# A change to a kernel

A Trainium2 kernel in raw Bass. Each change is traced through the code before it is run; then its result is given, and at the end why.

## The inputs

The reference program's inputs, by name, type and shape:

~~~text
L0_attn_x: float32 [32, 256, 128]
L0_attn_wq: float32 [128, 1024]
L0_attn_wk_down: float32 [128, 64]
L0_attn_wv_down: float32 [128, 64]
L0_attn_wk_up: float32 [32, 128]
L0_attn_wv_up: float32 [32, 128]
L0_attn_wo: float32 [1024, 128]
L0_ffn_switch_w: float32 [128, 8]
L0_ffn_switch_b: float32 [8]
L0_ffn_w1: float32 [8, 128, 512]
L0_ffn_b1: float32 [8, 512]
L0_ffn_w2: float32 [8, 512, 128]
L0_ffn_b2: float32 [8, 128]
L1_attn_w_qkv: float32 [384, 128]
L1_attn_w_out: float32 [128, 128]
L1_attn_b_out: float32 [128]
L1_ffn_w_gate: int32 [384, 128]
L1_ffn_w_up: int32 [384, 128]
L1_ffn_w_down: int32 [128, 384]
L2_attn_ln_gamma: float32 [128]
L2_attn_ln_beta: float32 [128]
L2_attn_W_in: float32 [128, 512]
L2_attn_b_in: float32 [512]
L2_attn_conv_w: float32 [256, 3]
L2_attn_conv_b: float32 [256]
L2_attn_W_delta: float32 [256, 256]
L2_attn_b_delta: float32 [256]
L2_attn_W_out: float32 [256, 128]
L2_attn_b_out: float32 [128]
L2_ffn_W1: float32 [8, 512, 128]
L2_ffn_b1: float32 [8, 512]
L2_ffn_W2: float32 [8, 128, 512]
L2_ffn_b2: float32 [8, 128]
L3_attn_w_in: float32 [256, 128]
L3_attn_b_in: float32 [256]
L3_attn_w_a: float32 [128, 1, 32]
L3_attn_b_a: float32 [128]
L3_attn_w_b: float32 [128, 1, 32]
L3_attn_b_b: float32 [128]
L3_attn_w_out: float32 [128, 256]
L3_attn_b_out: float32 [128]
L3_ffn_wqkv: float32 [2, 128, 1536]
L3_ffn_q_scale: float32 [2, 64]
L3_ffn_k_scale: float32 [2, 64]
L3_ffn_wo: float32 [2, 512, 128]
L3_ffn_ln_g: float32 [2, 128]
L3_ffn_ln_b: float32 [2, 128]
L3_ffn_w1: float32 [2, 128, 682]
L3_ffn_b1: float32 [2, 682]
L3_ffn_w2: float32 [2, 341, 128]
L3_ffn_b2: float32 [2, 128]
~~~

## The kernel

This version passes the check below. Parts that the changes do not touch are left out, as marked.

~~~python
import itertools
from contextlib import ExitStack
from dataclasses import dataclass
import numpy as np
import concourse.bass as bass
from concourse import mybir
F32 = mybir.dt.float32
I32 = mybir.dt.int32
U32 = mybir.dt.uint32
BF16 = mybir.dt.bfloat16
ALU = mybir.AluOpType
ACT = mybir.ActivationFunctionType
AX = mybir.AxisListType
P = 128
B, T = 32, 256
# ... lines 16 to 22 left out
HEADS, N_KV, LAT = 8, 2, 32
# ... lines 24 to 36 left out
        self.inc = (sem, by)
    def at(self, i, n=0):
        first = self.base + (n + 1) * self.by
        return (self.sem, i * (self.per * self.by) + first)
# ... lines 41 to 53 left out
COMPUTE = [
    "mean", "centered", "squared", "variance", "deviation", "logged", "scaled", "normed", "copied",
    "projected", "freed_act", "freed_dve", "scores", "masked", "rowmax", "exps", "turned", "lead_sb", "turned_sb",
    "mixed", "rowsum", "widened", "attended", "table", "sumsq", "rnorm", "straight", "crossed", "rotated", "unit",
# ... lines 58 to 60 left out
    "spread", "spread_sb", "q_ps", "q_sb", "k_ps", "k_sb", "v_ps", "v_sb", "o_ps", "o_sb",
# ... lines 62 to 99 left out
        ps = ctx.enter_context(nc.psum_tensor("banks", [P, 8, C], F32))
# ... lines 101 to 124 left out
def carve(area, *shapes):
    views, at = [], 0
    for shape in shapes:
        size = int(np.prod(shape))
        names = "abc"[:len(shape)]
        views.append(area[:, at:at + size].rearrange(f"p ({' '.join(names)}) -> p {' '.join(names)}",
                                                     **dict(zip(names[1:], shape[1:]))))
# ... lines 132 to 134 left out
    S = STEPS
# ... lines 136 to 138 left out
def bank(ps, n, *shape):
# ... lines 140 to 144 left out
    return v.rearrange(f"p ({' '.join(names)}) -> p {' '.join(names)}", **dict(zip(names[1:], shape[1:])))
def start(nc, m, a):
    S = STEPS
    with nc.Block() as block:
        @block.sync
        def _(sp):
            for k in range(8):
                at = slice(k * (N // 8), (k + 1) * (N // 8))
# ... lines 153 to 156 left out
        def _(pool):
# ... lines 158 to 167 left out
            for qb in range(2):
                pool.affine_select(out=m["causal"][:, qb, :], in_=m["causal"][:, qb, :], compare_op=ALU.is_ge,
                                   fill=NEG, base=qb * P, pattern=[[-1, T]], channel_multiplier=1)
                last = pool.affine_select(out=m["band"][:, qb, :], in_=m["band"][:, qb, :], compare_op=ALU.is_ge,
                                          fill=NEG, base=qb * P, pattern=[[-1, T]], channel_multiplier=1)
            last.then_inc(S["g1"].sem, 1)
            pool.wait_ge(S["g1"].sem, PRIME + 3)
            for qb in range(2):
                pool.affine_select(out=m["band"][:, qb, :], in_=m["band"][:, qb, :], compare_op=ALU.is_ge,
                                   fill=NEG, base=WINDOW - qb * P, pattern=[[1, T]], channel_multiplier=-1)
# ... lines 178 to 180 left out
def layer_norm(nc, ps, m, src, dst, ahead=(), clear=()):
    S, W = STEPS, 4
# ... lines 183 to 242 left out
def shift_in(pool, dst, src, i, u, width, free, parts=2, first=None):
    S = STEPS
# ... lines 245 to 248 left out
        at = (i * (parts * width) + u * width if first is None else first) + b * T
        pool.tensor_copy(dst[0:64, b, :], src[0:64, bass.ds(at, T)])
        last = pool.tensor_copy(dst[64:128, b, 1:T], src[64:128, bass.ds(at, T - 1)])
    last.then_inc(*S["copied"].inc)
# ... lines 253 to 293 left out
def first_norm(nc, ps, m, a, r, w, rows, sorted_x):
    S, R = STEPS, ROUNDS * 2
    with ExitStack() as mem:
        buf = on_chip(nc, mem)
        xc, sq, sd = buf("ln_xc", P, 4, C), buf("ln_sq", P, 4, C), buf("ln_sd", P, 2, C)
        both, sb, zeros = buf("ident_switch", P, P + EXPERTS), buf("switch_b", P, EXPERTS), buf("zero_rows", P, 8, P)
# ... lines 300 to 306 left out
        def tokens(c):
            return slice(c * C, (c + 1) * C)
        def tile_bank(c, k):
            return 4 + 2 * (c % 2) + k // 2, (k % 2) * (P + EXPERTS)
        with Stage(R, mean=1, centered=1, squared=1, variance=1, logged=1, deviation=1, normed=1, turned=1, turned_sb=1,
# ... lines 312 to 328 left out
            def _(pe):
                pe.wait_ge(S["g5"].sem, S["g5"].base + 1)
                for c in range(R + 4):
# ... lines 332 to 343 left out
                    if c >= 4:
# ... lines 345 to 351 left out
                        mm.then_inc(*S["turned"].inc)
            @block.scalar
            def _(act):
                act.preload_act_table_set("natural_log_exp_and_others")
                for c in range(R + 2):
                    if c < R:
                        act.wait_ge(*S["centered"].at(c, 0))
                        act.wait_ge(*S["variance"].at(c, -4))
                        act.activation(sq[:, c % 4], xc[:, c % 4], ACT.Square).then_inc(*S["squared"].inc)
                    if c >= 2:
                        act.wait_ge(*S["variance"].at(c, -2))
                        act.wait_ge(*S["normed"].at(c, -4))
                        act.activation(sd[:, c % 2], ps[:, 2 + c % 2], ACT.Ln, bias=m["eps"][:, 0:1])\
                            .then_inc(*S["logged"].inc)
                        act.wait_ge(*S["logged"].at(c, -2))
                        act.activation(sd[:, c % 2], sd[:, c % 2], ACT.Exp, scale=-0.5).then_inc(*S["deviation"].inc)
            @block.vector
            def _(dve):
                for c in range(R + 5):
                    if c < R:
                        dve.wait_ge(*S["mean"].at(c, 0))
                        dve.wait_ge(*S["normed"].at(c, -4))
                        dve.tensor_tensor(xc[:, c % 4], m["x"][:, tokens(c)], ps[:, c % 2], ALU.subtract)\
                            .then_inc(*S["centered"].inc)
                    if 5 <= c:
                        n = c - 5
                        b, _ = tile_bank(n, 0)
                        got = ps[:, b:b + 2, 0:2 * (P + EXPERTS)].rearrange("p b (k d) -> p b k d", k=2)
                        dve.wait_ge(*S["turned"].at(n, 0))
                        if n == 0:
                            dve.wait_ge(*early_in)
                        dve.tensor_copy(rows[:, 4 * n:4 * n + 4].rearrange("p (b k) d -> p b k d", b=2), got[:, :, :, 0:P])\
                            .then_inc(*S["turned_sb"].inc)
                        dve.tensor_tensor(r["lg"][:, 4 * n:4 * n + 4].rearrange("p (b k) e -> p b k e", b=2), got[:, :, :, P:],
                                          sb[:].unsqueeze(1).unsqueeze(1).to_broadcast([P, 2, 2, EXPERTS]), ALU.add)\
                            .then_inc(*S["v1"].inc)
                    if 2 <= c < R + 2:
                        dve.wait_ge(*S["deviation"].at(c, -2))
                        dve.tensor_tensor(m["xn"][:, tokens(c - 2)], xc[:, (c - 2) % 4], sd[:, c % 2], ALU.mult)\
                            .then_inc(*S["normed"].inc)
        S["g5"].base += 1
        S["loaded"].base += 16 * (len(early) + len(later) + TILES // 8 + 1)
        with Stage(1, prep=1, prep_sb=1), nc.Block() as block:
            @block.tensor
            def _(pe):
                for h in range(HEADS):
                    pe.matmul(ps[:, 0, h * LAT:(h + 1) * LAT], wqt[:, h], wkut[:], start=True, stop=True)
                for h in range(HEADS):
                    mm = pe.matmul(ps[32 * (h % 4):32 * (h % 4) + 32, 1, (h // 4) * P:(h // 4 + 1) * P], wvut[:],
                                   wo[:, h], start=True, stop=True)
                mm.then_inc(*S["prep"].inc)
            @block.vector
            def _(dve):
                low, high, causal = slice(0, 64), slice(64, P), m["causal"]
                dve.tensor_scalar(w["hide"][low, 0], causal[low, 0, 0:P], -1e30, None, ALU.max)
                dve.tensor_scalar(w["hide"][low, 1], causal[low, 1, 64:64 + P], -1e30, None, ALU.max)
                dve.tensor_scalar(w["hide"][high, 0], causal[high, 0, 64:64 + P], -1e30, None, ALU.max)
                dve.tensor_scalar(w["hide"][high, 1], causal[high, 0, 0:P], -1e30, None, ALU.max)
                dve.tensor_copy(w["one"][:], m["ident"][:])
                for c in range(2):
                    dve.tensor_copy(w["wk"][:, c], wkd[:, c * LAT:(c + 1) * LAT].unsqueeze(1).to_broadcast([P, 4, LAT]))
                dve.wait_ge(*S["prep"].at(0, 0))
                dve.tensor_scalar(w["wq"][:].rearrange("p c l -> p (c l)"), ps[:, 0, 0:2 * P], float(P) ** -0.5, None,
                                  ALU.mult)
                dve.tensor_copy(w["wv"][:], bank(ps, 1, 2, P)).then_inc(*S["prep_sb"].inc)
def latent_attention(nc, ps, m, w, first_pair, pairs, move, weights):
    S = STEPS
    W = 3 * P
    with ExitStack() as mem:
        buf = on_chip(nc, mem)
        wq, wk, wv, wvd, hide, one = (w[n] for n in ("wq", "wk", "wv", "wvd", "hide", "one"))
        xf = buf("xf", P, 2, T)
        qt, kt, v = buf("qt", P, 2, 2, T), buf("kt", P, 2, 2, T), buf("v_tok", P, 2, 2, N_KV * LAT)
        pr, nm, pt = buf("probs", P, 2, 4, W), buf("minus_max", P, 2, 2, 2, 2), buf("probs_t", P, 2, 4, W)
        sums, rs = buf("row_sums", P, 2, 2, HEADS), buf("inv_sums", P, 2, HEADS)
        wide = buf("inv_wide", P, 2, HEADS * LAT)
        rt, ot = buf("inv_spread", P, 2 * T), buf("ot", P, 2, T)
        def here(i, n, per):
            return there(i, n, per, pairs)
        def blocks(x, g, t):
# ... lines 432 to 438 stand in the diff
            for r in range(4):
                rows = slice(32 * r, 32 * r + 32)
                pe.matmul(ps[:, r, P:W], qt[rows, u, c, P:T], kt[rows, u, c, :], start=True, stop=False)
            for r in range(4):
                rows = slice(32 * r, 32 * r + 32)
                pe.matmul(ps[:, r, 0:P], qt[rows, u, c, 0:P], kt[rows, u, c, 0:P], start=False, stop=False)
            for s in range(2):
                for e in range(2):
                    rows = slice(64 * e, 64 * e + 64)
                    for h in range(2):
                        mm = pe.matmul(bank(ps, 2 * s + e, 3, P)[64 * h:64 * h + 64, ::2], one[rows, rows],
# ... lines 450 to 457 stand in the diff
                pe.wait_ge(*S["turned_sb"].at(i, 2 * (g - 1) + t))
            for k in range(4):
                mm = pe.transpose(ps[:, 4 + (g + t) % 2, k * P:(k + 1) * P], blocks(pr, g, t)[:, k * P:(k + 1) * P],
                                  m["ident"][:])
            mm.then_inc(*S["turned"].inc)
        def pe_mix(pe, i, g):
            u, c = g % 4 // 2, g % 2
            pe.wait_ge(*S["lead_sb"].at(i, g))
            pe.wait_ge(*S["turned_sb"].at(i, 2 * g + 1))
            if c == 0:
                pe.wait_ge(*S["v_sb"].at(i, g // 2))
                pe.wait_ge(*S["attended"].at(i, g // 2 - 1))
            for kb in range(2):
                for r in range(4):
                    mm = pe.matmul(ps[32 * r:32 * r + 32, 6, c * T + kb * P:(c + 1) * T], v[:, u, kb, c * LAT:(c + 1) * LAT],
                                   pt[:, g % 2, r, kb * T:T + kb * P], start=(kb == 0), stop=(kb == 1))
            mm.then_inc(*S["mixed"].inc)
        def pe_spread(pe, i, n):
            pe.wait_ge(*S["widened"].at(i, n))
            if here(i, n + 2, 2):
                pe.wait_ge(*S["k_sb"].at(i, n + 2))
            else:
                pe.wait_ge(*S["o_sb"].at(i, n - 1))
                if here(i, n + 1, 2):
                    pe.wait_ge(*S["v_sb"].at(i, n + 1))
            for c in range(2):
                for qb in range(2):
                    mm = pe.transpose(ps[:, 7, (2 * c + qb) * P:(2 * c + qb + 1) * P],
                                      wide[:, qb, c * P:(c + 1) * P], m["ident"][:])
            mm.then_inc(*S["spread"].inc)
        def pe_project(pe, i, n, w, name):
            for c in range(2):
                mm = pe.matmul(ps[:, 7, c * T:(c + 1) * T], w(c), xf[:, n % 2], start=True, stop=True)
            mm.then_inc(*S[name].inc)
        def pe_out(pe, i, n):
            pe.wait_ge(*S["attended"].at(i, n))
            for c in range(2):
                mm = pe.matmul(ps[:, 7, 0:T], wv[:, c], ot[:, c], start=(c == 0), stop=(c == 1))
            mm.then_inc(*S["o_ps"].inc)
        def pe_v(pe, i, n):
            for tb in range(2):
# ... lines 499 to 505 stand in the diff
            def _(pe):
                def slot(i, g):
                    u = g // 2
                    if here(i, g - 2, 4):
# ... lines 510 to 517 stand in the diff
                        if here(i, u + 1, 2):
                            pe.wait_ge(*S["q_sb"].at(i, u + 1))
                        if here(i, u - 1, 2):
                            pe_out(pe, i, u - 1)
                        if here(i, u + 1, 2):
                            pe_v(pe, i, u + 1)
                    if here(i, g - 1, 4):
                        pe_turn(pe, i, g - 1, 1)
                        pe_turn(pe, i, g - 1, 2)
                    if g % 2 == 0 and here(i, u + 1, 2):
                        if here(i, u - 1, 2):
                            pe.wait_ge(*S["spread_sb"].at(i, u - 1))
                        else:
                            pe.wait_ge(*S["k_sb"].at(i, u + 1))
                        pe_project(pe, i, u + 1, lambda c: wq[:, c], "q_ps")
                    if g % 2 == 1 and here(i, u + 2, 2):
                        pe.wait_ge(*S["copied"].at(i, u + 2))
# ... lines 535 to 540 stand in the diff
                tiles = iter(range(TOK))
                for i in range(-1, pairs + 1):
                    for u in range(2):
                        if here(i, u - 1, 2):
                            pool.wait_ge(*S["rowsum"].at(i, u - 1))
                            pool.wait_ge(*S["spread"].at(i, u - 2))
                            pool.tensor_copy(wide[:].rearrange("p q (h l) -> p (q h) l", l=LAT),
                                             rs[:].rearrange("p q h -> p (q h)").unsqueeze(2)
                                             .to_broadcast([P, 2 * HEADS, LAT])).then_inc(*S["widened"].inc)
                        if here(i, u + 2, 2):
                            at = (i * 2 + 2 * first_pair + u + 2) * T
                            pool.wait_ge(*S["v_ps"].at(i, u))
                            pool.tensor_copy(xf[:, u], m["xn"][:, at:at + T]).then_inc(*S["copied"].inc)
                        if here(i, u, 2):
                            move(pool, next(tiles))
                            if here(i, 2 * u - 1, 4):
                                pool.wait_ge(*S["turned_sb"].at(i, 2 * (2 * u - 1) + 1))
                            for t in itertools.islice(tiles, TOK // (2 * pairs) - 2):
                                move(pool, t)
                            pool.wait_ge(*S["turned_sb"].at(i, 2 * (2 * u) + 1))
                            move(pool, next(tiles))
                pool.wait_ge(*S["moved0"].at(0, TOK - 1))
            @block.sync
            def _(sp):
                for dst, src in weights:
                    sp.dma_start(dst, src).then_inc(S["loaded"].sem, 16)
                sp.wait_ge(S["loaded"].sem, S["loaded"].base + 16 * len(weights))
            @block.scalar
            def _(act):
                act.preload_act_table_set("exp_and_others")
                def exps(i, g):
                    u, c = g % 4 // 2, g % 2
                    act.wait_ge(*S["turned"].at(i, 3 * (g - 2) + 2))
# ... lines 574 to 588 stand in the diff
                        act.wait_ge(*S["k_ps"].at(i, u + 1))
                        act.activation(kt[:, 1 - u], bank(ps, 7, 2, T), ACT.Copy).then_inc(*S["k_sb"].inc)
                    if g % 2 == 1 and here(i, u + 1, 2):
                        act.wait_ge(*S["q_ps"].at(i, u + 1))
                        act.activation(qt[:, 1 - u], bank(ps, 7, 2, T), ACT.Copy).then_inc(*S["q_sb"].inc)
                    if here(i, g - 1, 4):
                        act.wait_ge(*S["turned"].at(i, 3 * (g - 1)))
                        act.wait_ge(*S["mixed"].at(i, g - 3))
                        act.activation(blocks(pt, g - 1, 0), ps[:, 4 + (g - 1) % 2], ACT.Copy).then_inc(*S["lead_sb"].inc)
                    if here(i, g, 4):
                        exps(i, g)
                written_out(pairs, 1, 1, lambda i: [slot(i, g) for g in range(4)])
            @block.vector
# ... lines 602 to 612 stand in the diff
                        dve.wait_ge(*S["mixed"].at(i, g - 2))
                    dve.tensor_copy(blocks(pt, g, t), ps[:, 4 + (g + t) % 2]).then_inc(*S["turned_sb"].inc)
# ... lines 615 to 621 stand in the diff
                        dve.wait_ge(*S["mixed"].at(i, 2 * u - 1))
                        dve.wait_ge(*S["spread_sb"].at(i, u - 1))
                        dve.wait_ge(*S["o_ps"].at(i, u - 2))
                        dve.tensor_tensor(ot[:], bank(ps, 6, 2, T), rt[:].rearrange("p (c t) -> p c t", c=2), ALU.mult)\
                            .then_inc(*S["attended"].inc)
                    if here(i, g, 4):
                        rowmax(i, g, 0)
                        rowmax(i, g, 1)
                    if g % 2 == 0 and here(i, u - 1, 2):
                        dve.wait_ge(*S["spread"].at(i, u - 1))
                        dve.wait_ge(*S["attended"].at(i, u - 2))
                        dve.tensor_copy(rt[:], ps[:, 7]).then_inc(*S["spread_sb"].inc)
                    if g % 2 == 1 and here(i, u + 1, 2):
                        dve.wait_ge(*S["v_ps"].at(i, u + 1))
                        dve.tensor_copy(v[:, 1 - u], ps[:, 7, T:T + P].rearrange("p (t l) -> p t l", t=2))\
                            .then_inc(*S["v_sb"].inc)
                    if g % 2 == 1 and here(i, u - 1, 2):
                        dve.wait_ge(*S["o_ps"].at(i, u - 1))
                        dve.wait_ge(S["first"].sem, PRIME)
                        dve.tensor_copy(m["s"][:, bass.ds((i * 2 + 2 * first_pair + u - 1) * T, T)], ps[:, 7, 0:T])\
                            .then_inc(*S["o_sb"].inc)
                    if here(i, g - 1, 4):
                        turned(i, g - 1, 1)
                        turned(i, g - 1, 2)
                written_out(pairs, 1, 1, lambda i: [slot(i, g) for g in range(4)])
        S["loaded"].base += 16 * len(weights)
def tile_rows(dram, first, count):
    return dram[:].rearrange("(t p) d -> p t d", p=P)[:, bass.ds(first, count), :]
def route(nc, ps, r):
    S = STEPS
    E = EXPERTS
    with ExitStack() as mem:
        buf = on_chip(nc, mem)
        ints = buf("iotas_i", P, E + TOK + TILES + 8, dt=I32)
        nums = buf("iotas", P, E + TOK + TILES + 8)
        rank, starts, tile_no = nums[:, 0:E], nums[:, E:E + TOK], nums[:, E + TOK:]
        before, ones = buf("before", P, P), buf("ones", P, E * TOK)
        mx, oh, ex, big = buf("top", P, TOK), buf("chosen", P, TOK, E), buf("ex", P, TOK, E), buf("first_top", P, TOK)
        cnt, cum, pos = buf("count", P, E, TOK), buf("cum_count", P, E, TOK), buf("pos", P, E, TOK)
        ends, tiles, rows, adj = buf("row_ends", P, E + 1), buf("tile_ends", P, E + 1), buf("rows", P, E), buf("adj", P, E)
        over, nt, posf = buf("over", P, E, TOK), buf("n_tiles", P, E), buf("pos_f", P, TOK)
        past, ef = buf("past", P, TILES + 8, E), buf("tile_f", P, TILES + 8)
        lg = r["lg"]
        ek = [P, E, TOK]
        with Stage(1, v1=25, a1=1, m1=1), nc.Block() as block:
            @block.gpsimd
            def _(pool):
                pool.iota(ints[:, 0:E], pattern=[[-1, E]], base=E, channel_multiplier=0)
                pool.iota(ints[:, E:E + TOK], pattern=[[P, TOK]], base=0, channel_multiplier=0)
                pool.iota(ints[:, E + TOK:], pattern=[[1, TILES + 8]], base=0, channel_multiplier=0)
                pool.memset(before[:], 1.0)
                pool.memset(ends[:], 0.0)
                pool.memset(tiles[:], 0.0)
                pool.memset(ones[:], 1.0).then_inc(S["g5"].sem, 1)
                pool.wait_ge(S["g5"].sem, S["g5"].base + 1)
                pool.tensor_copy(nums[:], ints[:])
                pool.affine_select(out=before[:], in_=before[:], compare_op=ALU.is_ge, fill=0.0, base=-1,
                                   pattern=[[1, P]], channel_multiplier=-1).then_inc(S["g5"].sem, 1)
            @block.tensor
            def _(pe):
                pe.wait_ge(S["g5"].sem, S["g5"].base + 2)
                pe.wait_ge(*S["v1"].at(0, 4))
                flat = oh[:].rearrange("p k e -> p (k e)")
                pe.matmul(ps[:, 2, :], before[:], flat, start=True, stop=True)
                pe.matmul(ps[:, 3, :], ones[:, 0:P], flat, start=True, stop=True).then_inc(*S["m1"].inc)
            @block.scalar
            def _(act):
                act.wait_ge(*S["v1"].at(0, 1))
                act.activation(ex[:], lg[:], ACT.Exp).then_inc(*S["a1"].inc)
            @block.vector
            def _(dve):
                dve.wait_ge(S["g5"].sem, S["g5"].base + 2)
                done = S["v1"].inc
                dve.tensor_reduce(mx[:], lg[:], AX.X, ALU.max).then_inc(*done)
                dve.wait_ge(*S["v1"].at(0, 0))
                dve.tensor_tensor(lg[:], lg[:], mx[:].unsqueeze(2).to_broadcast([P, TOK, E]), ALU.subtract)\
                    .then_inc(*done)
                dve.wait_ge(*S["v1"].at(0, 1))
                dve.scalar_tensor_tensor(oh[:], lg[:], 0.0, rank.unsqueeze(1).to_broadcast([P, TOK, E]),
                                         ALU.is_ge, ALU.mult).then_inc(*done)
                dve.wait_ge(*S["v1"].at(0, 2))
                dve.tensor_reduce(big[:], oh[:], AX.X, ALU.max).then_inc(*done)
# ... lines 704 to 707 left out
                dve.tensor_reduce(mx[:], ex[:], AX.X, ALU.add).then_inc(*done)
# ... lines 709 to 724 left out
                dve.tensor_reduce(nt[:], over[:], AX.X, ALU.add).then_inc(*done)
# ... lines 726 to 739 left out
                dve.tensor_reduce(posf[:], pos[:].rearrange("p e k -> p k e"), AX.X, ALU.add).then_inc(*done)
# ... lines 741 to 746 left out
                dve.tensor_reduce(ef[:], past[:], AX.X, ALU.add).then_inc(*done)
# ... lines 748 to 752 left out
def expert_tiles(nc, ps, m, r, up_w, down_w, bias2, sorted_x, sorted_y):
    S = STEPS
    G, LAG = TILES // 4, 2
    with ExitStack() as mem:
# ... lines 757 to 759 left out
        with Stage(1, turned=G, copied=G, up=TILES, gated=TILES, act_a=TILES, down=TILES, added=TILES, g1=TILES, g2=TILES,
                   fetched0=G // 3, fetched1=G // 3, fetched2=G // 3, stored0=G // 2, stored1=G // 2), nc.Block() as block:
            @block.sync
            def _(sp):
# ... lines 764 to 767 left out
                for g in range(G):
                    sp.wait_ge(*S["added"].at(0, 4 * g + 3))
                    sp.dma_start(tile_rows(sorted_y, 4 * g, 4), ys[:, g % 2]).then_inc(*S[f"stored{g % 2}"].inc)
                    if g + 3 < G:
                        sp.wait_ge(*S["turned"].at(0, g))
# ... lines 773 to 776 left out
            def _(pe):
                def turn(g):
                    pe.wait_ge(*S[f"fetched{g % 3}"].at(0, g // 3))
                    pe.wait_ge(*S["copied"].at(0, g - 1))
                    for k in range(4):
                        mm = pe.transpose(ps[:, 0, k * P:(k + 1) * P], xs[:, g % 3, k], m["ident"][:])
                    mm.then_inc(*S["turned"].inc)
                turn(0)
                for n in range(TILES + LAG):
                    if n < TILES:
                        pe.wait_ge(*S["g1"].at(0, n))
                        if n % 4 == 0:
                            pe.wait_ge(*S["copied"].at(0, n // 4))
# ... lines 790 to 829 left out
            def _(dve):
                def keep_turned(g):
                    dve.wait_ge(*S["turned"].at(0, g))
                    dve.wait_ge(*S["up"].at(0, 4 * (g - 1) - 1))
                    dve.tensor_copy(xt[:, g % 2], ps[:, 0]).then_inc(*S["copied"].inc)
# ... lines 835 to 851 left out
def gate_tokens(nc, ps, m, r, got):
    S, R = STEPS, ROUNDS * 2
    with ExitStack() as mem:
        gate = on_chip(nc, mem)("gate", P, 2, C)
        with Stage(R, silu=1, turned=1, weighed=1, added=1), nc.Block() as block:
# ... lines 857 to 865 left out
            def _(pe):
                for c in range(R):
# ... lines 868 to 871 left out
                    mm.then_inc(*S["turned"].inc)
            @block.vector
            def _(dve):
                for c in range(R + 1):
                    if c < R:
                        dve.wait_ge(*S["turned"].at(c, 0))
# ... lines 878 to 887 left out
def linear_attention(nc, ps, m, weights, ahead):
    S, R = STEPS, 2 * ROUNDS
    KV_AT, Q_AT, HEADS_AT, DEN_AT, OUT_AT = 0, 2, 3, 5, 6
    with ExitStack() as mem:
# ... lines 892 to 900 left out
        def tokens(c):
            return slice(c * C, (c + 1) * C)
# ... lines 903 to 906 left out
        with Stage(1, kv_ps=R, q_ps=R, k_exp=R, k_relu=R, v_sb=R, q_exp=R, q_relu=R, k_phi=R, q_phi=R, heads_ps=R,
# ... lines 908 to 927 left out
            def _(pe):
# ... lines 929 to 952 left out
                def attend(c):
# ... lines 954 to 956 left out
                    for b in range(2):
                        at = slice(b * T, (b + 1) * T)
# ... lines 959 to 962 left out
                    for b in range(2):
                        at = slice(b * T, (b + 1) * T)
# ... lines 965 to 977 left out
            def _(act):
                act.preload_act_table_set("exp_and_others")
                act.wait_ge(S["g5"].sem, S["g5"].base + 3)
                def heads(c):
# ... lines 982 to 1012 left out
                for c in range(R + 3):
                    if 1 <= c < R + 1:
                        heads(c - 1)
# ... lines 1016 to 1055 left out
def integer_ffn(nc, ps, m, raw, ahead, gb):
    S, R, W = STEPS, 2 * ROUNDS, 4
# ... lines 1058 to 1060 left out
    with ExitStack() as mem:
# ... lines 1062 to 1067 left out
        def tokens(c):
            return slice(c * C, (c + 1) * C)
# ... lines 1070 to 1074 left out
        with Stage(1, prep=2, gate_ps=FT * R, up=FT * R, act_a=FT * R, gated=FT * R, down=FT * R, silu=R, weighed=R,
                   added=R, mean=R, squared=R, variance=R, m3=R, deviation=R, centered=R, scaled=R, copied=R, normed=R,
                   m1=R, m2=R, rawmax=R, g2=R, g1=R, turned=R, widened=R), nc.Block() as block:
# ... lines 1078 to 1081 left out
            def _(pe):
# ... lines 1083 to 1090 left out
                def rows_back(c):
# ... lines 1092 to 1095 left out
                    mm.then_inc(*S["copied"].inc)
                def rows2_back(c):
                    pe.wait_ge(*S["g1"].at(0, c))
                    pe.wait_ge(*S["widened"].at(0, c - 1))
                    for t in range(W):
                        mm = pe.transpose(ps[:, BACK_AT, t * P:(t + 1) * P], rows2[:, c % 2, t], m["ident"][:])
                    mm.then_inc(*S["turned"].inc)
# ... lines 1103 to 1136 left out
            def _(act):
# ... lines 1138 to 1142 left out
                def scale(c):
                    act.wait_ge(*S["centered"].at(0, c))
                    act.wait_ge(*S["copied"].at(0, c - 3))
# ... lines 1146 to 1150 left out
                def copy(c):
                    act.wait_ge(*S["copied"].at(0, c))
                    act.activation(m["xn"][:, tokens(c)], ps[:, ROWS_AT], ACT.Copy).then_inc(*S["normed"].inc)
                def widen(c):
                    act.wait_ge(*S["turned"].at(0, c))
                    if c == 0:
                        act.wait_ge(S["loaded"].sem, S["loaded"].base + 16 * len(ahead))
                    act.activation(m["s"][:, tokens(c)], ps[:, BACK_AT], ACT.Identity, scale=gb[:, 0:1],
                                   bias=gb[:, 1:2]).then_inc(*S["widened"].inc)
# ... lines 1160 to 1184 left out
            def _(dve):
# ... lines 1186 to 1210 left out
                def scale2(c):
                    dve.wait_ge(*S["g2"].at(0, c))
                    dve.wait_ge(*S["g1"].at(0, c - 1))
                    dve.wait_ge(*S["turned"].at(0, c - 2))
# ... lines 1215 to 1255 left out
            def _(pool):
                for n in range(R + 1):
# ... lines 1258 to 1264 left out
                    if 1 <= n <= LATE:
                        c = n - 1
                        pool.wait_ge(*S["g2"].at(0, c))
                        pool.wait_ge(*S["turned"].at(0, c - 2))
# ... lines 1269 to 1286 left out
def scan_mixer(nc, ps, m, weights):
    S, R = STEPS, 2 * ROUNDS
    IT = INNER // P
    E = T + 1
    with ExitStack() as mem:
# ... lines 1292 to 1299 left out
        def tokens(c):
            return slice(c * C, (c + 1) * C)
# ... lines 1302 to 1305 left out
        with Stage(1, prep=3, prep_sb=1, value_ps=R, high_ps=R, padded=R, tapped=R, convolved=R, value=2 * R, gate_ps=2 * R, gate=2 * R, delta_ps=2 * R, tanh=2 * R, delta=2 * R,
# ... lines 1307 to 1401 left out
            def _(dve):
# ... lines 1403 to 1411 left out
                dve.tensor_reduce(conv_b[:], cw[:, 0], AX.X, ALU.add).then_inc(*S["prep"].inc)
# ... lines 1413 to 1460 left out
def grouped_ffn(nc, ps, m, a, ahead, clear):
    S, R, W = STEPS, 2 * ROUNDS, 4
# ... lines 1463 to 1465 left out
    with ExitStack() as mem:
# ... lines 1467 to 1472 left out
        def tokens(c):
            return slice(c * C, (c + 1) * C)
        with Stage(1, fetched0=2 * GROUPS, fetched1=2 * GROUPS, m1=GROUPS, v1=GROUPS, m2=R, silu=R, weighed=R, added=R, mean=R,
                   squared=R, variance=R, m3=R, deviation=R, centered=R, scaled=R, copied=R, normed=R), nc.Block() as block:
# ... lines 1477 to 1497 left out
            def _(pe):
# ... lines 1499 to 1509 left out
                for c in range(-1, R + 5):
# ... lines 1511 to 1520 left out
                    if 0 <= c - 5 < R:
# ... lines 1522 to 1526 left out
                        mm.then_inc(*S["copied"].inc)
# ... lines 1528 to 1533 left out
            def _(act):
                act.preload_act_table_set("silu_and_others")
                for c in range(R + 6):
# ... lines 1537 to 1541 left out
                    if 0 <= c - 6 < R:
                        n = c - 6
                        act.wait_ge(*S["copied"].at(0, n))
                        act.activation(m["xn"][:, tokens(n)], ps[:, BACK_AT], ACT.Copy).then_inc(*S["normed"].inc)
                    if 0 <= c - 4 < R:
                        n = c - 4
                        act.wait_ge(*S["centered"].at(0, n))
                        act.wait_ge(*S["copied"].at(0, n - 2))
# ... lines 1550 to 1603 left out
def conv_weights(nc, mem, m, area, a):
# ... lines 1605 to 1612 left out
    W = 3 * BLK
    for q, (w, b) in enumerate((("L3_attn_w_a", "L3_attn_b_a"), ("L3_attn_w_b", "L3_attn_b_b"))):
        for j in range(4):
            rows = slice(BLK * j, BLK * j + BLK)
# ... lines 1617 to 1627 left out
    S = STEPS
# ... lines 1629 to 1755 left out
def local_attention(nc, ps, m, weights, ahead, ffn_weights, after, out):
    S = STEPS
    QW = HEADS * DH
    R = TOK // 4
    with ExitStack() as mem:
# ... lines 1761 to 1770 left out
        nr, nm = buf("minus_raw", P, HEADS), buf("minus_max", P, 2, HEADS)
# ... lines 1772 to 1783 left out
        def here(i, n, per=4):
            return there(i, n, per, R)
# ... lines 1786 to 1800 left out
        def pe_scores(pe, i, k):
            tb, b0 = k % 2, 2 * (k % 2)
            for par in range(2):
                rows = slice(64 * par, 64 * par + 64)
# ... lines 1805 to 1808 left out
            for c in range(4):
                for par in range(2):
                    rows = slice(64 * par, 64 * par + 64)
# ... lines 1812 to 1818 left out
            mm.then_inc(*S["scores"].inc)
        def pe_turn(pe, i, k, h):
            pe.wait_ge(*S["exps"].at(i, 2 * k + h))
            if h:
                pe.wait_ge(*S["turned_sb"].at(i, 2 * k))
            for n in range(4):
                mm = pe.transpose(ps[:, 4, n * P:(n + 1) * P], pr[:, k % 2, 4 * h + n], m["ident"][:])
            mm.then_inc(*S["turned"].inc)
        def pe_mix(pe, i, k, h):
            tb = k % 2
            if h:
                pe.wait_ge(*S["turned_sb"].at(i, 2 * k + 1))
# ... lines 1831 to 1837 left out
            for n in range(4):
                at = slice((4 * h + n) * DH, (4 * h + n + 1) * DH)
# ... lines 1840 to 1842 left out
            mm.then_inc(*S["mixed"].inc)
        def pe_project_q(pe, i, k):
# ... lines 1845 to 1849 left out
            pe.wait_ge(*S["copied"].at(i, n // 2))
# ... lines 1851 to 1865 left out
        per = dict.fromkeys(["q_ps", "k_ps", "v_ps", "q_sb", "k_sb", "v_sb", "squared", "straight", "sumsq", "v1", "logged",
                             "rnorm", "crossed", "rotated", "unit", "qt_ps", "kt_ps", "qt_sb", "kt_sb", "scores",
                             "rawmax", "rowmax", "rowsum", "attended", "ot_ps", "ot_sb", "o_ps", "added"], 4)
        per.update(copied=2, v_mixed=2, exps=8, turned=8, turned_sb=8, mixed=8)
        with Stage(R, **per), Stage(1, prep=1, **ffn.per), nc.Block() as block:
# ... lines 1871 to 1879 left out
            def _(pool):
                pool.memset(hf[:], 0.0).then_inc(*S["prep"].inc)
                pool.wait_ge(*S["prep"].at(0, 0))
                def cross(i, k, w):
                    n = (k + 2) % 2
                    at = slice(w * QW, (w + 1) * QW)
# ... lines 1886 to 1889 left out
                def slot(i, k):
                    if here(i, k + 1):
                        heads = by_head(st[:, (k + 1) % 4, QW:])
                        pool.wait_ge(*S["rnorm"].at(i, k + 1))
                        pool.wait_ge(*S["rotated"].at(i, k + 1))
                        pool.tensor_tensor(heads, heads, rn[:, (k + 1) % 4, 8:].unsqueeze(2).to_broadcast([P, HEADS, DH]),
                                           ALU.mult).then_inc(*S["unit"].inc)
                    if here(i, k + 2):
# ... lines 1898 to 1901 left out
                        if here(i, k):
                            pool.wait_ge(*S["rowmax"].at(i, k))
                        cross(i, k, 1).then_inc(*S["crossed"].inc)
                    if k % 2 and here(i, k):
                        pool.wait_ge(*S["v_sb"].at(i, k))
                        pool.wait_ge(*S["mixed"].at(i, 2 * (k - 2) + 1))
# ... lines 1908 to 1914 left out
                    if k % 2 == 0 and here(i, k + 4):
# ... lines 1916 to 1919 left out
                        pool.wait_ge(*S["copied"].at(i, k // 2 + 2))
# ... lines 1921 to 1936 left out
            def _(pe):
                def slot(i, k):
# ... lines 1939 to 1949 left out
                    if here(i, k - 1):
                        pe_turn(pe, i, k - 1, 0)
# ... lines 1952 to 1955 left out
                    if here(i, k - 1):
                        pe_turn(pe, i, k - 1, 1)
# ... lines 1958 to 1971 left out
            def _(act):
                act.preload_act_table_set("natural_log_exp_and_others")
                def exps(i, k, heads):
                    for head in heads:
                        c, par = divmod(head, 2)
                        last = act.activation(pr[:, k % 2, head], ps[:, 2 * (k % 2) + par, c * P:(c + 1) * P], ACT.Exp,
                                              scale=rn[:, k % 4, head:head + 1], bias=nm[:, k % 2, 4 * par + c:4 * par + c + 1],
                                              accum_out=sums[:, k % 2, head:head + 1])
                    return last
                def slot(i, k):
                    if here(i, k + 1):
                        act.wait_ge(*S["qt_ps"].at(i, k + 1))
                        act.wait_ge(*S["scores"].at(i, k - 1))
# ... lines 1985 to 1996 left out
                    if here(i, k):
                        act.wait_ge(*S["rowmax"].at(i, k))
                        act.wait_ge(*S["turned"].at(i, 2 * (k - 2)))
                        act.wait_ge(*S["rowsum"].at(i, k - 2))
                        exps(i, k, range(0, 2))
                    if here(i, k + 1):
                        act.wait_ge(*S["kt_ps"].at(i, k + 1))
                        act.wait_ge(*S["scores"].at(i, k - 1))
# ... lines 2005 to 2009 left out
                    if here(i, k):
                        exps(i, k, range(2, 4)).then_inc(*S["exps"].inc)
                    if here(i, k + 2):
                        r = rn[:, (k + 2) % 4]
                        act.wait_ge(*S["v1"].at(i, k + 2))
                        act.wait_ge(*S["rowmax"].at(i, k - 2))
# ... lines 2016 to 2018 left out
                    if here(i, k + 1):
                        act.wait_ge(*S["v_ps"].at(i, k + 1))
                        act.wait_ge(*S["mixed"].at(i, 2 * (k - 2) + 1))
# ... lines 2022 to 2026 left out
                    if here(i, k):
                        act.wait_ge(*S["turned"].at(i, 2 * (k - 2) + 1))
                        exps(i, k, range(4, 8)).then_inc(*S["exps"].inc)
                written_out(R, 1, 1, lambda i: slots(i, slot, act, ffn.act))
            @block.vector
            def _(dve):
                dve.tensor_scalar(qks[:, 0], qks[:, 0], 8.0, None, ALU.mult)
                band = m["band"]
                low, high = slice(0, 64), slice(64, P)
# ... lines 2036 to 2045 left out
                def turned(i, k, h):
                    dve.wait_ge(*S["turned"].at(i, 2 * k + h))
                    dve.wait_ge(*S["mixed"].at(i, 2 * (k - 1) + h))
                    dve.tensor_copy(pt[:, h], ps[:, 4]).then_inc(*S["turned_sb"].inc)
                def slot(i, k):
                    if here(i, k - 2):
                        dve.wait_ge(*S["exps"].at(i, 2 * (k - 2) + 1))
                        dve.reciprocal(rs[:], sums[:, k % 2]).then_inc(*S["rowsum"].inc)
                        dve.wait_ge(*S["rowsum"].at(i, k - 2))
                        dve.wait_ge(*S["mixed"].at(i, 2 * (k - 2) + 1))
# ... lines 2056 to 2059 left out
                    if here(i, k):
                        dve.wait_ge(*S["scores"].at(i, k))
                        dve.wait_ge(*S["rnorm"].at(i, k))
                        dve.wait_ge(*S["rowmax"].at(i, k - 1))
                        dve.tensor_reduce(nr[:].rearrange("p (b c) -> p b c", b=2),
                                          ps[:, 2 * (k % 2):2 * (k % 2) + 2].rearrange("p b (c t) -> p b c t", c=4),
                                          AX.X, ALU.max, negate=True).then_inc(*S["rawmax"].inc)
                        dve.wait_ge(*S["rawmax"].at(i, k))
                        dve.tensor_tensor(nm[:, k % 2].rearrange("p (b c) -> p b c", b=2),
                                          nr[:].rearrange("p (b c) -> p b c", b=2),
                                          rn[:, k % 4, 0:HEADS].rearrange("p (c b) -> p b c", b=2), ALU.mult)\
                            .then_inc(*S["rowmax"].inc)
# ... lines 2072 to 2076 left out
                    if here(i, k - 1):
                        turned(i, k - 1, 0)
                    if here(i, k + 2):
                        dve.wait_ge(*S["squared"].at(i, k + 2))
                        dve.wait_ge(*S["logged"].at(i, k + 1))
                        dve.tensor_reduce(ss[:], by_head(sq[:]), AX.X, ALU.add).then_inc(*S["sumsq"].inc)
                        dve.wait_ge(*S["sumsq"].at(i, k + 2))
                        dve.tensor_scalar(ss[:], ss[:], 1e-24, None, ALU.max).then_inc(*S["v1"].inc)
                    if here(i, k - 1):
                        turned(i, k - 1, 1)
                    if here(i, k + 2):
# ... lines 2088 to 2091 left out
                        for w in range(2):
                            at = slice(w * QW, (w + 1) * QW)
# ... lines 2094 to 2114 left out
class Programs:
    per: dict
# ... lines 2117 to 2121 left out
def gelu_ffn(nc, ps, m, mem, weights, ready, LR, out, hs_home, h_home, rows_home, wide_home):
    S, R = STEPS, 2 * ROUNDS
# ... lines 2124 to 2137 left out
    per = dict.fromkeys(["g1", "mean", "centered", "m1", "variance", "m2", "deviation", "scaled", "normed", "m3", "t_add"], R)
    per.update(dict.fromkeys(["gate_ps", "up", "gelu", "gated", "down"], FT * R))
    if out is not None:
        per.update(dict.fromkeys(["tanh", "fused", "weighed", "both"], R))
# ... lines 2142 to 2163 left out
    def pe_program(pe, lo, hi):
        for e, c, f in steps(lo, hi):
            if e == -9:
                pe.wait_ge(*S["exps"].at(LR - 1, 5))
            if e == -6:
                pe.wait_ge(*S["exps"].at(LR - 1, 7))
            if e == -3:
                pe.wait_ge(*ready)
            if e == -2:
                pe.wait_ge(*S["turned_sb"].at(LR - 1, 7))
# ... lines 2174 to 2241 left out
    def dve_program(dve, lo, hi):
        def finish(c):
            at = slice(c * C, (c + 1) * C)
# ... lines 2245 to 2303 left out
def lay_out(x):
    x = {k: np.asarray(v) for k, v in x.items()}
    d = dict(x)
# ... lines 2307 to 2338 left out
~~~

## The check

Each version is built for the chip and then run in the instruction-level simulator with its race detector on. The run must end, and the outputs must be finite and agree with the reference within bounds. A version can fail by a data race, a semaphore race, a deadlock, NaN or inf, wrong values, a read of memory that it has not written, or a refusal by the build. The simulator fills memory that was never written with NaN and refuses most reads of bytes that still belong to an earlier tile.

## Change 1, to the kernel above

~~~diff
--- before.py
+++ after.py
@@ -432,7 +432,7 @@
             return x[:, g % 2].rearrange("p h w -> p (h w)")[:, 4 * t * P:4 * (t + 1) * P]
         def pe_scores(pe, i, g):
             u, c = g % 4 // 2, g % 2
-            pe.wait_ge(*S["exps"].at(i, g - 1))
+            pe.wait_ge(*S["exps"].at(i, 2 * (g - 1) + 1))
             if c == 0:
                 pe.wait_ge(*S["k_sb"].at(i, g // 2))
                 pe.wait_ge(*S["q_sb"].at(i, g // 2))
@@ -450,8 +450,10 @@
                                        hide[rows, h:h + 1].to_broadcast([64, 2, P]), start=False, stop=True)
                 mm.then_inc(*S["scores"].inc)
         def pe_turn(pe, i, g, t):
-            if t == 0 and not here(i, g + 1, 4):
-                pe.wait_ge(*S["exps"].at(i, g))
+            if t == 0:
+                pe.wait_ge(*S["exps"].at(i, 2 * g))
+            if t == 1 and not here(i, g + 1, 4):
+                pe.wait_ge(*S["exps"].at(i, 2 * g + 1))
             if t == 2:
                 pe.wait_ge(*S["lead_sb"].at(i, g))
             else:
@@ -499,7 +501,7 @@
                 mm = pe.matmul(ps[:, 7, T + tb * 64:T + (tb + 1) * 64], xf[:, n % 2, tb * P:(tb + 1) * P], wvd[:],
                                start=True, stop=True)
             mm.then_inc(*S["v_ps"].inc)
-        names = dict(copied=2, scores=8, rowmax=8, exps=4, turned=12, lead_sb=4, turned_sb=8, mixed=4, rowsum=2, widened=2, spread=2,
+        names = dict(copied=2, scores=8, rowmax=12, exps=8, turned=12, lead_sb=4, turned_sb=8, mixed=4, rowsum=2, widened=2, spread=2,
                      spread_sb=2, attended=2, q_ps=2, q_sb=2, k_ps=2, k_sb=2, v_ps=2, v_sb=2, o_ps=2, o_sb=2)
         with Stage(pairs, **names), Stage(1, moved0=TOK), nc.Block() as block:
             @block.tensor
@@ -510,8 +512,6 @@
                         pe_mix(pe, i, g - 2)
                     if here(i, g, 4):
                         pe_scores(pe, i, g)
-                    if here(i, g - 1, 4):
-                        pe_turn(pe, i, g - 1, 0)
                     if g % 2 == 0 and here(i, u - 1, 2):
                         pe_spread(pe, i, u - 1)
                     if g % 2 == 1:
@@ -535,6 +535,8 @@
                         pe.wait_ge(*S["v_sb"].at(i, u + 1))
                         pe.wait_ge(*S["o_sb"].at(i, u - 1))
                         pe_project(pe, i, u + 2, lambda c: wk[:, c].rearrange("p r l -> p (r l)"), "k_ps")
+                    if here(i, g, 4):
+                        pe_turn(pe, i, g, 0)
                 written_out(pairs, 1, 1, lambda i: [slot(i, g) for g in range(4)])
             @block.gpsimd
             def _(pool):
@@ -574,15 +576,15 @@
                     if c == 0:
                         act.wait_ge(*S["rowsum"].at(i, g // 2 - 2))
                     for s in range(2):
-                        act.wait_ge(*S["rowmax"].at(i, 2 * g + s))
                         for e in range(2):
+                            act.wait_ge(*S["rowmax"].at(i, 3 * g + (2 if s else e)))
                             for qb in range(2):
                                 span = slice(qb * P, P + qb * T)
                                 head = 4 * c + 2 * s + e
                                 last = act.activation(pr[:, g % 2, 2 * s + e, span], ps[:, 2 * s + e, span], ACT.Exp,
                                                       bias=nm[:, g % 2, s, qb, e:e + 1],
                                                       accum_out=sums[:, u, qb, head:head + 1])
-                    last.then_inc(*S["exps"].inc)
+                        last.then_inc(*S["exps"].inc)
                 def slot(i, g):
                     u = g // 2
                     if g % 2 == 0 and here(i, u + 1, 2):
@@ -602,11 +604,13 @@
             def _(dve):
                 def rowmax(i, g, s):
                     dve.wait_ge(*S["scores"].at(i, 2 * g + s))
-                    dve.wait_ge(*S["exps"].at(i, g - 2))
-                    for qb in range(2):
-                        last = dve.tensor_reduce(nm[:, g % 2, s, qb], ps[:, 2 * s:2 * s + 2, qb * P:P + qb * T], AX.X,
-                                                 ALU.max, negate=True)
-                    last.then_inc(*S["rowmax"].inc)
+                    dve.wait_ge(*S["exps"].at(i, 2 * (g - 2) + 1))
+                    for heads in (slice(0, 2),) if s else (slice(0, 1), slice(1, 2)):
+                        for qb in range(2):
+                            last = dve.tensor_reduce(nm[:, g % 2, s, qb, heads],
+                                                     ps[:, 2 * s + heads.start:2 * s + heads.stop, qb * P:P + qb * T],
+                                                     AX.X, ALU.max, negate=True)
+                        last.then_inc(*S["rowmax"].inc)
                 def turned(i, g, t):
                     dve.wait_ge(*S["turned"].at(i, 3 * g + t))
                     if t == 1:
@@ -615,7 +619,7 @@
                 def slot(i, g):
                     u = g // 2
                     if g % 2 == 0 and here(i, u - 1, 2):
-                        dve.wait_ge(*S["exps"].at(i, g - 1))
+                        dve.wait_ge(*S["exps"].at(i, 2 * (g - 1) + 1))
                         dve.wait_ge(*S["widened"].at(i, u - 2))
                         dve.reciprocal(rs[:], sums[:, 1 - u]).then_inc(*S["rowsum"].inc)
                     if g % 2 == 1 and here(i, u - 1, 2):
~~~

### Trace

1. The diff, hunk by hunk.
   - `pe_scores`: the wait on `exps` goes from index `g-1` to `2*(g-1)+1`.
   - `pe_turn`: t=0 now always waits for `exps` 2g. t=1 waits for `exps` 2g+1 only when no group g+1 exists.
   - `names`: `rowmax` 8 to 12, `exps` 4 to 8.
   - PE `slot`: `pe_turn(g-1, 0)` is removed after the scores, and `pe_turn(g, 0)` is added at the slot's end (PSUM banks 4 and 5, semaphore `turned`).
   - ACT `exps`: the wait moves inside the `e` loop with index `3*g + (2 if s else e)`, and the increment comes once per `s`.
   - DVE `rowmax`: s=0 is split into one reduction pair and one increment per head; s=1 stays joint.
   - DVE rowsum: the wait becomes `exps` index `2*(g-1)+1`.

2. Counts. Per group, `rowmax` increments twice for s=0 and once for s=1, which is 3, so 12 over four groups. `exps` increments twice per group, so 8. Both match `names`. `at` gives `i*per*by + base + (n+1)*by`, so group 0 of pair 0 has `rowmax` thresholds 1, 2, 3 above base and `exps` thresholds 1, 2. Group 3 has `rowmax` 10, 11, 12 and `exps` 7, 8. Group 0 of pair 1 starts at 13 and 9, with no gap. Every printed user of the two names in this stage (`pe_scores`, `pe_turn`, `rowmax`, rowsum, `exps`) carries the new index.

3. Does the transpose t=0 read only what the first half of the exponentials wrote? `blocks(pr, g, t)` takes columns 4tP to 4(t+1)P of a `[4, 3P]` slot. For t=0 that is blocks 0 to 3: all of head row 0 and the first block of row 1. `exps` with s=0 writes rows 0 and 1, and its last activation increments. So threshold 2g suffices, and ACT's concurrent writes to rows 2 and 3 touch other bytes.

4. t=1 reads blocks 4 to 7, which include row 2, so it needs the second half. In slot g+1, `pe_scores(g+1)` precedes `pe_turn(g, 1)` and waits for `exps` 2g+1. For the very last group no scores follow: at i=pairs, g=0 the call is `pe_turn(pairs, -1, 1)`, `here(pairs, 0, 4)` is false, and the explicit wait has index -1, the last increment of the previous pair. t=2 follows t=1 on the same queue. Covered at both ends.

5. Order of `turned`. Slot 0 now issues (0,0); slot 1 issues (0,1), (0,2), (1,0); slot 4 issues (3,1), (3,2), (4,0). The sequence remains 3g+t, so the waits `turned` 3(g-1), 3(g-2)+2 and 3g+t keep their meaning.

6. Can the earlier transpose overwrite a bank still being read? (g,0) writes bank 4+g%2. The previous writer of that bank was (g-1,1), copied out by DVE as `turned_sb` 2(g-1). The `else` branch waits for `turned_sb` 2(g-1)+t, which at t=0 is exactly that. The next writer there, (g,2), waits for `lead_sb` g, the ACT copy of (g,0). (g,1) uses the other bank and waits for `turned_sb` 2(g-1)+1, the copy of (g-1,2). For g=0 of pair 0 the index -2 is at or below base and passes; the banks are then unused within this stage.

7. Do DVE and ACT meet in one PSUM bank? The Trainium skill's PSUM page says two engines in one bank and quadrant collide, even two reads. For s=0, ACT e=0 reads bank 0 after `rowmax` 3g, which follows both DVE reductions of `ps[:, 0:1]`; DVE then reads `ps[:, 1:2]`, bank 1. ACT e=1 waits for 3g+1 before touching bank 1. DVE then reads banks 2 and 3 while ACT is in 0 or 1. For s=1 both heads wait for 3g+2, after the joint reduction. PE is in banks 2 and 3 only before `scores` 2g+1, which DVE awaits first. No meeting remains.

8. `nm` bytes. DVE writes `nm[:, g%2, s, qb, heads]`, one column for s=0, while ACT may read the neighbouring column; the bytes differ. Reuse two groups later waits for `exps` 2(g-2)+1, both halves. Shapes: input `[P,1,128]` or `[P,1,256]`, output `[P,1]`; the joint form gives `[P,2]`. These are fp32 VectorE reductions with one PSUM input, which is legal.

9. Do `pr` and `sums` stay protected? `exps(g)` still waits for `turned` 3(g-2)+2 before refilling `pr[:, g%2]`. Rowsum waits for the second increment of group g-1, so all sums of that unit are written. `pe_scores(g+1)` waits for the second increment too, and ACT had itself awaited every `rowmax` of the group, so DVE's reads of banks 0 to 3 are also finished.

10. Deadlock: PE now stops at the end of slot g for the first half of `exps(g)`.
   - ACT slot g before that: `k_sb`/`q_sb` need projections issued in PE slot g-1; `lead_sb(g-1)` needs `turned` 3(g-1), now at the end of PE slot g-1, and `mixed` g-3.
   - DVE's `rowmax(g)` needs `scores` from PE slot g. Ahead of it, for even g, rowsum needs `exps(g-1)` and an older `widened`; for odd g, `attended` needs `mixed` 2u-1 from the start of PE slot g.
   - `turned_sb` 2(g-1) is produced by DVE at the end of slot g from (g-1,1), issued earlier in PE slot g. DVE's steps between need `spread`, `v_ps` and `o_ps` of PE slot g, all ahead of the new call.

11. The projections before the new call. For even g, `spread_sb` u-1 needs `spread`, which needs `widened` u-1, and Pool needs rowsum u-1 from the start of DVE slot g. For odd g, `copied` u+2 comes in Pool step u before Pool's waits on `turned_sb` of that step. Neither depends on PE slot g+1, so no cycle forms.

12. Weighing: no fault found. The riskiest new access is ACT reading bank 0 while DVE is still reducing group g; `act.wait_ge(*S["rowmax"].at(i, 3 * g + (2 if s else e)))` keeps the banks apart. The added early wait closes without a cycle. The forecast is a pass.

Verdict before the run: it passes the check (chance of passing: 94 in 100).

### Result

The version passed the check. It also gave the right result on a Trainium2 chip.

## Why change 1 passed

A near version failed with a data race:

~~~text
PsumBankConflict: PSUM bank conflict (core 0): Activation READ(banks) and the earlier DVE READ(banks) both use PSUM bank 0, partitions 0-31, and nothing orders them: the earlier instruction is DVE instruction #101 and engine Activation is only synchronized with DVE instructions through #100.
Prior Instruction I-3560 : DVE TensorReduce out=[dt.float32@minus_max_6_set+2:[[16, 128], [1, 2]]] in=[dt.float32@banks_set+128:[[4096, 128], [512, 2], [1, 256]]] op=AluOpType.max axis=AxisListType.X negate=True  update:S[rowmax]++1
[cut]
~~~

From that version to this one:

~~~diff
--- before.py
+++ after.py
@@ -502,5 +502,5 @@
                                start=True, stop=True)
             mm.then_inc(*S["v_ps"].inc)
-        names = dict(copied=2, scores=8, rowmax=16, exps=8, turned=12, lead_sb=4, turned_sb=8, mixed=4, rowsum=2, widened=2, spread=2,
+        names = dict(copied=2, scores=8, rowmax=12, exps=8, turned=12, lead_sb=4, turned_sb=8, mixed=4, rowsum=2, widened=2, spread=2,
                      spread_sb=2, attended=2, q_ps=2, q_sb=2, k_ps=2, k_sb=2, v_ps=2, v_sb=2, o_ps=2, o_sb=2)
         with Stage(pairs, **names), Stage(1, moved0=TOK), nc.Block() as block:
@@ -577,7 +577,7 @@
                         act.wait_ge(*S["rowsum"].at(i, g // 2 - 2))
                     for s in range(2):
-                        for qb in range(2):
-                            act.wait_ge(*S["rowmax"].at(i, 4 * g + 2 * s + qb))
-                            for e in range(2):
+                        for e in range(2):
+                            act.wait_ge(*S["rowmax"].at(i, 3 * g + (2 if s else e)))
+                            for qb in range(2):
                                 span = slice(qb * P, P + qb * T)
                                 head = 4 * c + 2 * s + e
@@ -606,7 +606,10 @@
                     dve.wait_ge(*S["scores"].at(i, 2 * g + s))
                     dve.wait_ge(*S["exps"].at(i, 2 * (g - 2) + 1))
-                    for qb in range(2):
-                        dve.tensor_reduce(nm[:, g % 2, s, qb], ps[:, 2 * s:2 * s + 2, qb * P:P + qb * T], AX.X, ALU.max,
-                                          negate=True).then_inc(*S["rowmax"].inc)
+                    for heads in (slice(0, 2),) if s else (slice(0, 1), slice(1, 2)):
+                        for qb in range(2):
+                            last = dve.tensor_reduce(nm[:, g % 2, s, qb, heads],
+                                                     ps[:, 2 * s + heads.start:2 * s + heads.stop, qb * P:P + qb * T],
+                                                     AX.X, ALU.max, negate=True)
+                        last.then_inc(*S["rowmax"].inc)
                 def turned(i, g, t):
                     dve.wait_ge(*S["turned"].at(i, 3 * g + t))
~~~

The likeliest break is ACT reading a PSUM bank that DVE is still reducing. The code now lets ACT start the `s` = 0 pair of group g before all maxima of that pair exist; before, it waited for the whole pair.

The near version counted one `rowmax` per `qb`. Its ACT line `act.wait_ge(*S["rowmax"].at(i, 4 * g + 2 * s + qb))` passed at `qb` 0, after the reduction of columns 0 to 127 of both banks. DVE #101, `in=[dt.float32@banks_set+128:[[4096, 128], [512, 2], [1, 256]]]`, is the `qb` 1 reduction over banks 0 and 1. ACT was synchronized only through #100, so both read bank 0. The columns need not overlap.

In the passing version the `s` = 0 work is split by head, hence by bank: `ps[:, 2 * s + heads.start:2 * s + heads.stop, ...]`. The increment follows both `qb` reductions. `act.wait_ge(*S["rowmax"].at(i, 3 * g + (2 if s else e)))` then admits ACT to bank 0 while DVE is in bank 1, and for `s` = 1 waits for the joint pair. Before change 1, one increment after both `qb` covered each bank pair.

The deciding rule comes from the message and the Trainium skill's PSUM page: two engines may not be in one bank and quadrant together, even for reads. The page reports wrong data on the chip from such reads; no chip run of the near version is shown.

The trace in hindsight. The forecast was right. Step 7 decided it: bank 0 is released only after both `qb` reductions of `ps[:, 0:1]`, and step 12 names the same line as the riskiest. Recounted, the numbers hold: `rowmax` 3 per group and 12 per pair, `exps` 2 and 8, with group 0 of the next pair at 13 and 9. Step 4 relies on `there`, and the trip order in steps 5, 10 and 11 on `written_out`; both bodies are left out. The passing run settles, for the simulator, the doubts on deadlock (10, 11) and on the early transpose (3, 6). The right result on a Trainium2 chip is reported separately.

To carry over. When a change lets ACT start on a PSUM reduction that DVE has only partly finished, check that each increment frees a whole bank in the quadrants ACT reads and not merely a column range, since two reads of one bank and quadrant by two engines already conflict when nothing orders them.
